# Linear attention followed by a top-2 mixture-of-experts layer with capacity

A Trainium2 kernel in raw Bass, and a series of changes to it. Each change is traced through the code, then its result is given.

The kernel handles eight sequences of 1024 tokens as a software pipeline. In step t the engines work on the neighbouring sequences t, t - 1 and t - 2, and a fixed head starts the first ones. The tensor engine makes K, Q, the attention state, the output projection, the router logits and the expert positions in eight named PSUM banks. The scalar engine does exponentials and copies, and the vector engine does statistics, normalisation, top-2 choice and placement. Tokens are then gathered by expert in chunks of 256 rows, multiplied through the two expert matrices as high and low parts, weighted and sent back. Everything is ordered by counting semaphores, and several SBUF tensors reuse the bytes of scratch that is already dead.

## The inputs

The reference program's inputs, by name, type and shape:

~~~text
L0_attn_x: float32 [8, 1024, 128]
L0_attn_w_qkv: float32 [384, 128]
L0_attn_w_out: float32 [128, 128]
L0_ffn_W_router: float32 [8, 128]
L0_ffn_b_router: float32 [8]
L0_ffn_experts_inter: float32 [8, 128, 512]
L0_ffn_experts_out: float32 [8, 512, 128]
~~~

## The kernel

This version passes the check below. Parts that the changes do not touch are left out, as marked.

~~~python
from contextlib import ExitStack
import concourse.bass as bass
from concourse import mybir
F32 = mybir.dt.float32
F32R = mybir.dt.float32r
BF16 = mybir.dt.bfloat16
I32 = mybir.dt.int32
U32 = mybir.dt.uint32
ALU = mybir.AluOpType
ACT = mybir.ActivationFunctionType
AX = mybir.AxisListType
P = 128
HEADS = 16
TOP = 2
LN_EPS = 1e-5
NORM_MIN = 1e-6
ON_QUEUE = 16
HEAD_WARM = (14, 8)
FAR = 16384.0
class Seq:
    def __init__(self, n, parity, half):
        self.n, self.u, self.half = n, parity, half
    @staticmethod
    def fixed(n):
        return Seq(n, n % 2, n // 2)
# ... lines 26 to 38 left out
    def __init__(self, eng, sem, per, first=0):
        self.eng, self.sem, self.per, self.first = eng, sem, per, first
    def begin(self, b):
        self.base, self.j = (b.n - self.first) * self.per, 0
# ... lines 43 to 47 left out
    def after(self, j):
        self.eng.wait_ge(self.sem, self.base + j)
    def link(self, ins):
        self.after(self.tick(ins))
    def end(self):
        assert self.j == self.per, (self.j, self.per)
def moe_layer(nc, x, w_qkv, w_out, w_router, b_router, w_inter, w_exp_out, out):
    NB, S, D = x.shape
    E, _, I = w_inter.shape
    TILES = S // P
    CH = 2
    TC = TILES // CH
    HD = D // HEADS
    CAP = -(-NB * S * 5 // (E * 4))
    ET = CAP // P
    PAIR = 2
    NCH = ET // PAIR
    IB = I // P
    PAY = D + 2 * E
    ROWS = NB * S * TOP
    ON = D + HEADS
    AHEAD = 2
    CHUNKS = E * NCH
    KEPT = 16
    EARLY = 4
    WIDE = 4
    COLD = (2, 3, 4)
    assert D == P and CAP % P == 0 and ET % PAIR == 0 and TC * P == 512
    x_v = x.rearrange("b (p t) d -> b p t d", p=P)
    out_v = out.rearrange("b (p t) d -> b p t d", p=P)
    shares = nc.dram_tensor("shares", [ROWS, D], F32).ap()
    shares_v = shares.rearrange("(b p t) d -> b p (t d)", b=NB, p=P)
    places = nc.dram_tensor("places", [E * CAP, PAY], F32).ap()
    blank_v = places.rearrange("(e p t) c -> e p (t c)", e=E, p=P)
    places_v = places.rearrange("(e m p t) c -> e m p (t c)", e=E, m=NCH, p=P)
    w2_v = w_exp_out.rearrange("e (c p) h -> e p c h", p=P)
    with ExitStack() as ctx:
        def sb(name, shape, dt=F32):
            return ctx.enter_context(nc.sbuf_tensor(name, shape, dt))
        def sem(name):
            return ctx.enter_context(nc.semaphore(name))
        bank = [ctx.enter_context(nc.psum_tensor(f"bank{i}", [P, 512], F32)) for i in range(8)]
        ident = sb("ident", [P, P])
        ident_bf = sb("ident_bf", [P, P], BF16)
        before = sb("before", [P, P], BF16)
        ones_bf = sb("ones_bf", [P, P], BF16)
# ... lines 94 to 98 left out
        w_t = sb("w_t", [P, 4, P])
        wr_t = sb("wr_t", [P, E])
        minus_one = sb("minus_one", [P, 1])
        pair_id = sb("pair_id", [P, NB, TILES])
# ... lines 103 to 106 left out
        gt_sb = sb("gt_sb", [P, D])
        kvn = sb("kvn", [P, ON])
        nrm = sb("nrm", [P, CH, TC * HEADS])
        rnrm = sb("rnrm", [P, CH, TC * HEADS])
        logit = sb("logit", [P, TILES, E])
        top_val = sb("top_val", [P, TILES, 8])
        top_idx = sb("top_idx", [P, TILES, 8], U32)
# ... lines 114 to 132 left out
        with nc.sbuf_tensor("pair_late", [P, NB - EARLY, TILES, TOP, D], F32) as pair_late:
# ... lines 134 to 136 left out
        with nc.sbuf_tensor("x1t", [P, CH, 512], F32) as x1t:
            pass
        rt_hl = [sb(f"rt_{h}", [P, 2, PAIR * P], F32R) for h in ("hi", "lo")]
        with nc.sbuf_tensor("w_raw", [P, 4, P], F32) as w_raw:
            pass
        with nc.sbuf_tensor("short", [P, NCH, E, NB - 1], F32) as short, \
                nc.sbuf_tensor("late", [P, NCH, E], F32) as late, \
                nc.sbuf_tensor("not_full", [P, NB - 1, E], F32) as not_full, \
                nc.sbuf_tensor("last_chunk", [P, NB - 1, E], F32) as last_chunk, \
                nc.sbuf_tensor("last_of", [P, NB - 1], F32) as last_of:
            pass
        yt = sb("yt", [P, 2, PAIR * P])
        with nc.sbuf_tensor("w1", [P, E, I], F32) as w1:
            pass
        hid_hl = [sb(f"hid_{h}", [P, 2, IB, PAIR * P], F32R) for h in ("hi", "lo")]
        with nc.sbuf_tensor("empty", [P, ET, PAY], F32) as empty, \
                nc.sbuf_tensor("zeros", [P, TILES * TOP * D], F32) as zeros, \
                nc.sbuf_tensor("wr_raw", [E, P], F32) as wr_raw, \
                nc.sbuf_tensor("wr_raw_t", [P, E], F32) as wr_raw_t, \
                nc.sbuf_tensor("ones_f", [P, P], F32) as ones_f, \
                nc.sbuf_tensor("centre", [P, P], F32) as centre:
            pass
        yo = sb("yo", [P, KEPT, PAIR, D])
        with nc.sbuf_tensor("pair_early", [P, EARLY, TILES, TOP, D], F32) as pair_early:
# ... lines 161 to 215 left out
        pair_summed, out_ready, out_stored = sem("pair_summed"), sem("out_ready"), sem("out_stored")
        b_t0, b_t1, b_k, b_q, b_g, b_o0, b_o1, b_y = bank
        o_bank = [b_o0, b_o1]
        def k_bank(s, c):
            return b_o0 if c == 1 and isinstance(s.n, int) and s.n == 0 else b_k
        b_t = [b_t0, b_t1]
        GT0, KV0 = 160, 320
        POS0 = TILES * E
        def run(eng, step, first, last, loop):
            def doer(b, t, last_t):
                def do(work, k, *part, first=0):
                    if t - k >= first and last_t - k < NB:
                        work(b.shift(-k), *part)
# ... lines 229 to 250 left out
        def pair(b):
            return pair_early[:, b] if b < EARLY else pair_late[:, b - EARLY]
        def w1_bank(e):
            return b_q if e % 2 else b_k
        block = ctx.enter_context(nc.Block())
        @block.sync
        def _(sp):
            def load_x(b):
                wait(sp, x_in[b.u], b.half * ON_QUEUE)
                sp.dma_start(xs[:, b.n, :, 0:D], x_v[b.n]).then_inc(x_in[b.u], ON_QUEUE)
# ... lines 261 to 263 left out
            sp.dma_start(wr_raw[:], w_router).then_inc(w_in, ON_QUEUE)
            sp.dma_start(bias_e[:], b_router.rearrange("(a e) -> a e", a=1).to_broadcast([P, E])).then_inc(wr_in, ON_QUEUE)
            load_x(Seq.fixed(1))
            with sp.Fori(1, NB // 2) as i:
# ... lines 268 to 272 left out
            def load_w2(e):
                wait(sp, w2_lo_ready, e - 1)
                sp.dma_start(w2[:, e % 2], w2_v[e]).then_inc(w2_in[e % 2], ON_QUEUE)
# ... lines 276 to 304 left out
        def _(pool):
# ... lines 306 to 326 left out
            g.iota(number_e[:], pattern=[[0, TILES], [1, E]], base=0, channel_multiplier=0,
                   allow_small_or_imprecise_dtypes=True).then_inc(const_done, 1)
            g.iota(base_e[:], pattern=[[0, TILES], [CAP, E]], base=int(FAR), channel_multiplier=0,
                   allow_small_or_imprecise_dtypes=True).then_inc(const_done, 1)
            g.iota(pair_id[:], pattern=[[TOP * S, NB], [TOP, TILES]], base=0, channel_multiplier=TOP * TILES,
                   allow_small_or_imprecise_dtypes=True).then_inc(payload_ids, 1)
            g.iota(limit[:], pattern=[[PAIR * P, NCH]], base=PAIR * P, channel_multiplier=0,
                   allow_small_or_imprecise_dtypes=True).then_inc(limits_set, 1)
            def arrived(b):
                pool.wait_ge(sent[b], TILES * TOP * ON_QUEUE)
                pool.sem_inc(landed, 1)
# ... lines 338 to 391 left out
            def settled(c):
                pool.wait_ge(shared[c % KEPT], (c // KEPT + 1) * (PAIR * ON_QUEUE))
                pool.sem_inc(stored, 1)
# ... lines 395 to 408 left out
        def _(pe):
            mm, turn = nc.tensor.matmul, nc.tensor.transpose
            pe.wait_ge(const_done, 8)
            pe.wait_ge(w_in, 3 * ON_QUEUE)
            for c in range(4):
                turn(b_t0[:, c * P:(c + 1) * P], w_raw[:, c, :], ident[:])
            turn(b_t1[:, 0:E], wr_raw[:], ident[0:E, 0:E]).then_inc(w_turned, 1)
            def plus_one(b_out):
                mm(b_out[:].rearrange("p (k n) -> p k n", n=P), ones_bf[0:1, :],
                   ones_bf[0:1, :].rearrange("p (a n) -> p a n", a=1).to_broadcast([1, TC, P]), start=True, stop=False)
            def turn_x(s, c):
                pe.wait_ge(xn_ready, s.n * CH + (c + 1))
                wait(pe, x1t_ready[c], s.n - 1)
                for k in range(TC):
                    ins = turn(b_t[c][:, k * P:(k + 1) * P], xn[:, s.u, c * TC + k, 0:D], ident[:])
                ins.then_inc(x_turned[c], 1)
            def make_k(s, c):
# ... lines 426 to 429 left out
                plus_one(b)
                for k in range(TC):
                    ins = mm(b[:, k * P:(k + 1) * P], xt[:, c, k * P:(k + 1) * P], w_t[:, 1, :],
                             start=False, stop=(k == TC - 1))
                ins.then_inc(k_made, 1)
            def make_q(s, c):
                pe.wait_ge(xt_ready[c], s.n + 1)
                wait(pe, phiq_ready, s.n * CH + c)
                plus_one(b_q)
                mm(b_q[:], w_t[:, 0, :], xt[:, c, :], start=False, stop=True).then_inc(q_made, 1)
            def make_g(s, c):
                pe.wait_ge(phik_ready, s.n * CH + (c + 1))
                if c == 0:
                    wait(pe, kvn_ready, s.n)
                for k in range(TC):
                    ins = mm(b_g[:, 0:D + 1], phik[:, c, k * P:(k + 1) * P], xn[:, s.u, c * TC + k, :],
                             start=(c == 0 and k == 0), stop=(c == 1 and k == TC - 1))
                ins.then_inc(g_made if c else g_half, 1)
            def turn_g(s):
                pe.wait_ge(g_kept, s.n + 1)
                turn(b_g[:, GT0:GT0 + P], g_sb[:, 0:D], ident[:]).then_inc(g_turned, 1)
            def make_kv(s):
                pe.wait_ge(gt_kept, s.n + 1)
                mm(b_g[:, KV0:KV0 + P], gt_sb[:], w_t[:, 2, :], start=True, stop=True).then_inc(kv_made, 1)
            def make_o(s, c):
                if c == 0:
                    pe.wait_ge(kvn_ready, s.n + 1)
                pe.wait_ge(phiq_ready, s.n * CH + (c + 1))
                wait(pe, o_ready, s.n * CH + c)
                for k in range(TC):
                    ins = mm(o_bank[k // 2][:, (k % 2) * 256:(k % 2) * 256 + ON],
                             phiqt[:, s.u, c, k * P:(k + 1) * P], kvn[:], start=True, stop=True)
                ins.then_inc(o_made, 1)
            def turn_o(s, c):
                pe.wait_ge(o_ready, s.n * CH + (c + 1))
                wait(pe, xt_ready[c], s.n + 2, NB)
                wait(pe, x1t_ready[c], s.n)
                for k in range(TC):
                    ins = turn(b_t[c][:, k * P:(k + 1) * P], on[:, c, k * P:(k + 1) * P], ident[:])
                ins.then_inc(o_turned[c], 1)
            def make_y(s, c):
# ... lines 471 to 473 left out
                else:
                    pe.wait_ge(x1_ready, s.n * CH + 1)
                for k in range(TC):
                    ins = mm(b_y[:, k * P:(k + 1) * P], ot[:, c, k * P:(k + 1) * P], w_t[:, 3, :],
                             start=True, stop=True)
                ins.then_inc(y_made, 1)
            def turn_x1(s, c):
                pe.wait_ge(x1_ready, s.n * CH + (c + 1))
                wait(pe, ot_ready[c], s.n + 1)
                for k in range(TC):
                    ins = turn(b_t[c][:, k * P:(k + 1) * P], xs[:, s.n, c * TC + k, 0:D], ident[:])
                ins.then_inc(x1_turned[c], 1)
            def route(s, c):
                pe.wait_ge(x1t_ready[c], s.n + 1)
                if c == 0:
                    pe.wait_ge(x1_ready, s.n * CH + CH)
                    pe.wait_ge(wr_centred, 1)
                for k in range(TC):
                    j = c * TC + k
                    ins = mm(b_y[:, j * WIDE * E:(j + 1) * WIDE * E].rearrange("p (a e) -> p a e", e=E),
                             x1t[:, c, k * P:(k + 1) * P],
                             wr_t[:].rearrange("p (a e) -> p a e", a=1).to_broadcast([P, WIDE, E]),
                             start=True, stop=True)
                if c == 1:
                    ins.then_inc(logits_made, 1)
            def positions(s):
                pe.wait_ge(mask_ready, s.n + 1)
                pos = b_y[:, POS0:2 * POS0].rearrange("p (t e) -> p t e", e=E)
                mm(pos, ones_bf[:], seen[:, s.n:s.n + 1, :].to_broadcast([P, TILES, E]),
                   start=True, stop=False)
                for j in range(TILES):
                    m = mask_bf[:, j:j + 1, :]
                    if j < TILES - 1:
                        mm(pos[:, j + 1:, :], ident_bf[:], m.to_broadcast([P, TILES - 1 - j, E]),
                           start=False, stop=False)
                    ins = mm(pos, before[:], m.to_broadcast([P, TILES, E]), start=False, stop=(j == TILES - 1))
                ins.then_inc(pos_made, 1)
            def centre_w1(e):
                if e == 0:
                    pe.wait_ge(w1_in, E * ON_QUEUE)
                    pe.wait_ge(centre_set, 1)
                    pe.wait_ge(phik_ready, NB * CH)
                elif e == 1:
                    pe.wait_ge(phiq_ready, NB * CH)
                wait(pe, w1_lo_ready, e - 1)
                mm(w1_bank(e)[:], centre[:], w1[:, e, :], start=True, stop=True).then_inc(w1_centred, 1)
            def count():
                pe.wait_ge(spots_ready, NB - 1)
                mm(b_g[:, 0:(NB - 1) * E], ones_bf[:], seen[:, 1:NB, :].rearrange("p b e -> p (b e)"),
                   start=True, stop=True).then_inc(counts_made, 1)
            def keep_clock(n, free):
                for k in range(n):
                    mm(free[:].rearrange("p (a n) -> p a n", n=P), ident_bf[:],
                       ident_bf[:].rearrange("p (a n) -> p a n", a=1).to_broadcast([P, TC, P]), start=True, stop=True)
            def head():
                a, b = Seq.fixed(0), Seq.fixed(1)
                turn_x(a, 0)
                turn_x(a, 1)
                make_k(a, 0)
                make_k(a, 1)
                make_q(a, 0)
                make_g(a, 0)
                make_q(a, 1)
                make_g(a, 1)
                turn_x(b, 0)
                keep_clock(6, b_o1)
                turn_g(a)
                turn_x(b, 1)
                make_kv(a)
                make_o(a, 0)
                make_k(b, 0)
                make_o(a, 1)
                turn_o(a, 0)
                make_y(a, 0)
                make_k(b, 1)
                turn_o(a, 1)
                make_y(a, 1)
                turn_x1(a, 0)
                make_q(b, 0)
                turn_x1(a, 1)
                route(a, 0)
                route(a, 1)
                make_g(b, 0)
                make_q(b, 1)
                make_g(b, 1)
                keep_clock(4, b_o1)
                positions(a)
            def step(do, t):
                if t == NB + 1:
                    count()
                do(turn_g, 1)
                do(turn_x1, 2, 1, first=1)
                do(route, 2, 0, first=1)
                if t == NB + 1:
                    centre_w1(7)
                do(make_kv, 1)
                do(route, 2, 1, first=1)
                if t in COLD:
                    keep_clock(6, b_o1)
                do(make_o, 1, 0)
                if t == NB:
                    centre_w1(0)
                do(turn_x, 0, 0)
                do(make_k, 0, 0)
                if t == NB:
                    keep_clock(5, b_t1)
                do(make_o, 1, 1)
                if t == NB:
                    centre_w1(1)
                do(turn_x, 0, 1)
                do(turn_o, 1, 0)
                if t == NB + 1:
                    keep_clock(10, b_o1)
                do(positions, 2, first=1)
                if t == NB:
                    centre_w1(2)
                    keep_clock(5, b_t1)
                    centre_w1(3)
                do(make_q, 0, 0)
                do(make_k, 0, 1)
                do(make_y, 1, 0)
                do(turn_o, 1, 1)
                if t == NB:
                    centre_w1(4)
                do(make_g, 0, 0)
                do(make_y, 1, 1)
                if t == NB:
                    centre_w1(5)
                do(make_q, 0, 1)
                do(make_g, 0, 1)
                do(turn_x1, 1, 0)
                if t == NB:
                    centre_w1(6)
            for k in range(HEAD_WARM[0]):
                turn(b_o1[:, 0:P], ident[:], ident[:])
            pe.wait_ge(w_kept, 1)
            mm(b_y[:, 0:E], ones_f[:], wr_raw_t[:], start=True, stop=True).then_inc(wr_summed, 1)
            for k in range(HEAD_WARM[1]):
                turn(b_o1[:, 0:P], ident[:], ident[:])
            head()
            run(pe, step, 2, NB + 1, (NB + 2, NB + 2))
            def products(out, weights, moving):
                terms = [(w[a], x[b]) for w, x in zip(weights, moving) for a, b in ((0, 0), (0, 1), (1, 0))]
                for j, (w, x) in enumerate(terms):
                    ins = mm(out, w, x, start=(j == 0), stop=(j == len(terms) - 1))
                return ins
            def turn_rows(c):
                e, v = c % E, c % 2
                pe.wait_ge(rows_in[e], (c // E + 1) * ON_QUEUE)
                wait(pe, rt_lo_ready, c - 1)
                for k in range(PAIR):
                    ins = turn(bank[v][:, k * P:(k + 1) * P], rows[:, e, k, 0:D], ident[:])
                ins.then_inc(r_turned, 1)
            def hidden(c):
                e, v = c % E, c % 2
                if c == 0:
                    keep_clock(8, b_o1)
                    pe.wait_ge(w1_lo_ready, E)
                if c == 1:
                    pe.wait_ge(needs_set, 1)
                pe.wait_ge(rt_lo_ready, c + 1)
                for i in range(IB):
                    ins = products(bank[2 + 2 * v + i // 2][:, (i % 2) * 256:(i % 2) * 256 + PAIR * P],
                                   [[w[:, e, i * P:(i + 1) * P] for w in w1_hl]], [[r[:, v, :] for r in rt_hl]])
                    if i % 2:
                        ins.then_inc(h_made, 1)
            def expert_out(c):
                e, v = c % E, c % 2
                if c == 0:
                    pe.wait_ge(w2_lo_ready, E)
                if c == 1:
                    pe.wait_ge(places_read, NB)
                pe.wait_ge(h_lo_ready, c * 2 + 2)
                wait(pe, yo_ready, c - 1)
# ... lines 648 to 658 left out
        def _(act):
            f = nc.scalar.activation
            def first_norm(s, c):
# ... lines 662 to 664 left out
                elif isinstance(s.n, int) and s.n == 0:
                    act.wait_ge(half_normed, 1)
                    act.sem_inc(xn_ready, 1)
                    return
                for j in range(c * TC, (c + 1) * TC):
                    ins = f(xn[:, s.u, j, 0:D], xs[:, s.n, j, 0:D], ACT.Identity,
                            bias=ln[:, s.u, 9, TILES + j:TILES + j + 1], scale=ln[:, s.u, 8, TILES + j:TILES + j + 1])
# ... lines 672 to 688 left out
            def keep_gt(s):
                act.wait_ge(g_turned, s.n + 1)
                nc.scalar.copy(gt_sb[:], b_g[:, GT0:GT0 + P]).then_inc(gt_kept, 1)
# ... lines 692 to 700 left out
            def keep_x1t(s, c):
                act.wait_ge(x1_turned[c], s.n + 1)
                wait(act, logits_made, s.n)
                nc.scalar.copy(x1t[:, c, :], b_t[c][:]).then_inc(x1t_ready[c], 1)
            def exp_logits(s):
                wait(act, mask_ready, s.n)
                act.wait_ge(shifted, s.n + 1)
                f(expo[:], expo[:], ACT.Exp).then_inc(exps, 1)
            def w1_hi(e):
                act.wait_ge(w1_centred, e + 1)
                nc.scalar.copy(w1_hl[0][:, e], w1_bank(e)[:]).then_inc(w1_hi_ready, 1)
# ... lines 712 to 715 left out
            def head():
                a, b, c = (Seq.fixed(n) for n in range(3))
                rough_root(a.shift(-AHEAD))
                first_norm(a, 0)
                keep_xt(a, 0)
                first_norm(a, 1)
                keep_xt(a, 1)
                rough_root(a.shift(1 - AHEAD))
                exp_k(a, 0)
                exp_k(a, 1)
                first_norm(b, 0)
                exp_q(a, 0)
                exp_q(a, 1)
                keep_xt(b, 0)
                first_norm(b, 1)
                keep_g(a)
                keep_gt(a)
                keep_xt(b, 1)
                exp_k(b, 0)
                keep_ot(a, 0)
                exp_k(b, 1)
                keep_ot(a, 1)
                keep_x1t(a, 0)
                exp_q(b, 0)
                keep_x1t(a, 1)
                rough_root(a)
                exp_q(b, 1)
                exp_logits(a)
                keep_g(b)
                keep_gt(b)
                first_norm(c, 0)
                keep_xt(c, 0)
                first_norm(c, 1)
                w2_hi(0)
            def step(do, t):
                do(exp_k, 1, 0)
                do(keep_xt, 1, 1)
                do(keep_ot, 2, 0)
                if t == NB + 1:
                    w1_hi(2)
                    w1_hi(3)
                do(exp_q, 1, 0)
                do(keep_ot, 2, 1)
                do(exp_k, 1, 1)
                if t == NB + 1:
                    w1_hi(4)
                    w1_hi(5)
                    w2_hi(7)
                do(exp_q, 1, 1)
                do(keep_g, 1)
                do(keep_x1t, 2, 0)
                do(rough_root, 2, first=-AHEAD)
                if t == NB + 1:
                    w1_hi(6)
                do(keep_gt, 1)
                do(keep_x1t, 2, 1)
                if t == NB + 1:
                    w1_hi(7)
                do(first_norm, 0, 0)
                do(exp_logits, 2)
                if t == NB:
                    w1_hi(0)
                    w1_hi(1)
                do(keep_xt, 0, 0)
                do(first_norm, 0, 1)
                if t <= NB:
                    w2_hi(t - 2)
# ... lines 783 to 791 left out
            def relu(c):
                v = c % 2
                for h in range(2):
                    act.wait_ge(h_made, c * 2 + h + 1)
                    if h == 0:
                        wait(act, e_made, c - 1)
                    f(hid_hl[0][:, v, 2 * h:2 * h + 2, :].rearrange("p i n -> p (i n)"), bank[2 + 2 * v + h][:],
                      ACT.Relu).then_inc(h_hi_ready, 1)
# ... lines 800 to 806 left out
        def _(dve):
# ... lines 808 to 819 left out
            o_links, choose_links, weigh_links, place_links = (
                Chain(dve, c, n) for c, n in ((o_chain, 4 * CH), (choose_chain, 4), (weigh_chain, 4), (place_chain, 4)))
            def first_stats(*numbers):
                for s in map(Seq.fixed, numbers):
                    dve.wait_ge(x_in[s.u], (s.half + 1) * ON_QUEUE)
                    for k in range(TILES):
                        ins = v.bn_stats(stats[:, s.n, TILES + k, :], xs[:, s.n, k, 0:D])
                    ins.then_inc(stats1_ready, 1)
# ... lines 828 to 854 left out
            def phi_k(s, c):
                dve.wait_ge(k_exp, s.n * CH + (c + 1))
                wait(dve, g_made if c else g_half, s.n)
                v.scalar_tensor_tensor(out=phik[:, c, :], in0=k_bank(s, c)[:], scalar=1.0, in1=kx[:, c, :],
                                       op0=ALU.max, op1=ALU.min).then_inc(phik_ready, 1)
            def phi_q(s, c):
                dve.wait_ge(q_exp, s.n * CH + (c + 1))
                wait(dve, o_made, (s.n - 1) * CH)
                v.scalar_tensor_tensor(out=phiqt[:, s.u, c, :], in0=b_q[:], scalar=1.0, in1=qx[:, c, :],
                                       op0=ALU.max, op1=ALU.min).then_inc(phiq_ready, 1)
            def mask_kv(s):
                dve.wait_ge(kv_made, s.n + 1)
                wait(dve, o_made, s.n * CH)
                v.tensor_tensor(kvn[:, 0:D], b_g[:, KV0:KV0 + P], head_mask[:].rearrange("p h j -> p (h j)"),
                                ALU.mult)
                v.tensor_scalar(kvn[:, D:ON], head_sel[:], g_sb[:, D:D + 1], None, ALU.mult).then_inc(kvn_ready, 1)
            def normalise_o(s, c):
                dve.wait_ge(o_made, s.n * CH + (c + 1))
                wait(dve, o_turned[c], s.n)
                ch = o_links
                if c == 0:
                    ch.begin(s)
                else:
                    ch.base, ch.j = s.n * ch.per, ch.per // 2
                def heads(h):
                    return slice(h * 2 * HEADS, (h + 1) * 2 * HEADS)
                floored = [ch.tick(v.tensor_scalar(
                    nrm[:, c, heads(h)].rearrange("p (k n) -> p k n", k=2),
                    o_bank[h][:].rearrange("p (k n) -> p k n", n=256)[:, :, D:ON], NORM_MIN, None, ALU.max))
                    for h in range(2)]
                inverse = []
                for h in range(2):
                    ch.after(floored[h])
                    inverse.append(ch.tick(v.reciprocal(rnrm[:, c, heads(h)], nrm[:, c, heads(h)])))
                for h in range(2):
                    ch.after(inverse[h])
                    src = o_bank[h][:].rearrange("p (k n) -> p k n", n=256)[:, :, 0:D]
                    r = rnrm[:, c, heads(h)].rearrange("p (k h a) -> p k h a", k=2, a=1)
                    ins = v.tensor_tensor(
                        on[:, c, h * 256:(h + 1) * 256].rearrange("p (k h j) -> p k h j", k=2, j=HD),
                        src.rearrange("p k (h j) -> p k h j", j=HD), r.to_broadcast([P, 2, HEADS, HD]), ALU.mult)
                ins.then_inc(o_ready, 1)
            def residual(s, c):
                dve.wait_ge(y_made, s.n * CH + (c + 1))
                half = xs[:, s.n, c * TC:(c + 1) * TC, 0:D]
                v.tensor_tensor(half, b_y[:].rearrange("p (t d) -> p t d", d=D), half, ALU.add).then_inc(x1_ready, 1)
                dve.wait_ge(x1_ready, s.n * CH + (c + 1))
                for k in range(TC):
                    ins = v.bn_stats(stats[:, s.n + AHEAD, c * TC + k, :], half[:, k, :])
                if c == CH - 1:
                    ins.then_inc(stats2_ready, 1)
            def bcast_e(m):
                return m[:].rearrange("p (a e) -> p a e", a=1).to_broadcast([P, TILES, E])
            def wide(m):
                return m.rearrange("p (t a) -> p t a", a=1).to_broadcast([P, TILES, E])
            def choose(s):
                dve.wait_ge(logits_made, s.n + 1)
                dve.wait_ge(ln_ready, s.n + (AHEAD + 1))
                ch = choose_links
                ch.begin(s)
                v.tensor_tensor(logit[:], b_y[:, 0:TILES * WIDE * E].rearrange("p (t e) -> p t e", e=WIDE * E)[:, :, 0:E],
                                wide(ln[:, s.u, 8, 0:TILES]), ALU.mult).then_inc(logits_kept, 1)
                dve.wait_ge(logits_kept, s.n + 1)
                ch.link(v.tensor_tensor(logit[:], logit[:], bcast_e(bias_e), ALU.add))
                for k in range(TILES):
                    ins = v.max(top_val[:, k, :], logit[:, k, :])
                ch.link(ins)
                v.tensor_tensor(expo[:], logit[:], top_val[:, :, 0:1].to_broadcast([P, TILES, E]),
                                ALU.subtract).then_inc(shifted, 1)
                for k in range(TILES):
                    ins = v.max_index(top_idx[:, k, :], top_val[:, k, :], logit[:, k, :])
                ch.link(ins)
                ch.link(v.tensor_tensor(
                    chosen[:], number_e[:].rearrange("p (a t) e -> p a t e", a=1).to_broadcast([P, TOP, TILES, E]),
                    top_idx[:, :, 0:TOP].rearrange("p t (k a) -> p k t a", a=1).to_broadcast([P, TOP, TILES, E]),
                    ALU.is_equal))
                ch.end()
                v.tensor_tensor(either[:], chosen[:, 0], chosen[:, 1], ALU.add)
            def weigh(s):
                dve.wait_ge(exps, s.n + 1)
                weight, number = xs[:, s.n, :, D:D + E], xs[:, s.n, :, D + E:PAY].bitcast(I32)
                ch = weigh_links
                ch.begin(s)
                summed = ch.tick(v.tensor_reduce(total[:, 0, :], expo[:], AX.X, ALU.add))
                v.tensor_tensor(number, chosen[:, 1], wide(pair_id[:, s.n, :]), ALU.add)
                ch.after(summed)
                ch.link(v.reciprocal(total[:, 1, :], total[:, 0, :]))
                ch.link(v.tensor_tensor(total[:, 2, :], total[:, 1, :], ln[:, s.u, 8, 0:TILES], ALU.mult))
                v.tensor_tensor(weight, expo[:], wide(total[:, 2, :]), ALU.mult)
                wait(dve, pos_made, s.n)
                v.scalar_tensor_tensor(out=mask_bf[:], in0=expo[:], scalar=0.0, in1=either[:],
                                       op0=ALU.is_gt, op1=ALU.mult).then_inc(mask_ready, 1)
                dve.wait_ge(mask_ready, s.n + 1)
                ch.link(v.scalar_tensor_tensor(out=base_m[:], in0=mask_bf[:], scalar=-FAR, in1=base_e[:],
                                               op0=ALU.mult, op1=ALU.add))
                ch.end()
            def find_places(s):
                dve.wait_ge(pos_made, s.n + 1)
                ch = place_links
                ch.begin(s)
                pos = b_y[:, POS0:2 * POS0].rearrange("p (t e) -> p t e", e=E)
                ch.tick(v.tensor_scalar(over[:], pos, float(CAP), FAR, ALU.is_ge, ALU.mult))
                v.tensor_tensor(place[:], pos, base_m[:], ALU.add).then_inc(places_read, 1)
                dve.wait_ge(places_read, s.n + 1)
                moved = ch.tick(v.tensor_tensor(place[:], place[:], over[:], ALU.add))
                v.tensor_reduce(taken[:], mask_bf[:].rearrange("p t e -> p e t"), AX.X, ALU.add)
                ch.after(moved)
                ch.link(v.tensor_tensor(
                    place_k[:].rearrange("p k t e -> p k (t e)"), chosen[:].rearrange("p k t e -> p k (t e)"),
                    place[:].rearrange("p (a t) e -> p a (t e)", a=1).to_broadcast([P, TOP, TILES * E]), ALU.mult))
                v.tensor_tensor(seen[:, s.n + 1], seen[:, s.n], taken[:], ALU.add)
                ch.link(v.tensor_reduce(choice[:], place_k[:], AX.X, ALU.add))
                ch.end()
                v.tensor_copy(spot[:, s.n], choice[:]).then_inc(spots_ready, 1)
            def keep_weights():
                dve.wait_ge(w_turned, 1)
                v.tensor_copy(w_t[:].rearrange("p c d -> p (c d)"), b_t0[:])
                v.tensor_copy(wr_raw_t[:], b_t1[:, 0:E])
                dve.wait_ge(const_done, 8)
                v.tensor_copy(ident_bf[:], ident[:]).then_inc(w_kept, 1)
                v.tensor_scalar(centre[:], ident[:], -1.0 / D, None, ALU.add).then_inc(centre_set, 1)
            def half_norm():
                dve.wait_ge(ln_ready, 1)
                for j in range(TC, TILES):
                    ins = v.tensor_scalar(xn[:, 0, j, 0:D], xs[:, 0, j, 0:D], ln[:, 0, 8, TILES + j:TILES + j + 1],
                                          ln[:, 0, 9, TILES + j:TILES + j + 1], ALU.mult, ALU.add)
                ins.then_inc(half_normed, 1)
            def centre_router():
                dve.wait_ge(wr_in, ON_QUEUE)
                dve.wait_ge(payload_ids, 1)
                dve.wait_ge(wr_summed, 1)
                v.scalar_tensor_tensor(out=wr_t[:], in0=b_y[:, 0:E], scalar=-1.0 / D, in1=wr_raw_t[:],
                                       op0=ALU.mult, op1=ALU.add).then_inc(wr_centred, 1)
            def head():
                a, b = Seq.fixed(0), Seq.fixed(1)
                first_stats(0)
                spread(a.shift(-AHEAD))
                keep_weights()
                newton(a.shift(-AHEAD))
                half_norm()
                first_stats(1)
                spread(a.shift(1 - AHEAD))
                newton(a.shift(1 - AHEAD))
                centre_router()
                phi_k(a, 0)
                phi_k(a, 1)
                first_stats(2)
                phi_q(a, 0)
                phi_q(a, 1)
                mask_kv(a)
                normalise_o(a, 0)
                phi_k(b, 0)
                normalise_o(a, 1)
                residual(a, 0)
                phi_k(b, 1)
                residual(a, 1)
                spread(a)
                phi_q(b, 0)
                newton(a)
                choose(a)
                phi_q(b, 1)
                weigh(a)
                find_places(a)
                first_stats(3)
            def low(out, x, hi):
                return v.tensor_tensor(out, x, hi.bitcast(F32), ALU.subtract)
            def w1_lo(e):
                dve.wait_ge(w1_hi_ready, e + 1)
                low(w1_hl[1][:, e], w1_bank(e)[:], w1_hl[0][:, e]).then_inc(w1_lo_ready, 1)
            def w2_lo(e):
                dve.wait_ge(w2_hi_ready, e + 1)
                low(w2_hl[1][:, e], w2[:, e % 2], w2_hl[0][:, e]).then_inc(w2_lo_ready, 1)
            def find_needs():
                dve.wait_ge(limits_set, 1)
                dve.wait_ge(counts_made, 1)
                v.tensor_tensor(
                    short[:], b_g[:, 0:(NB - 1) * E].rearrange("p (a b e) -> p a e b", a=1, e=E).to_broadcast([P, NCH, E, NB - 1]),
                    limit[:].rearrange("p (m a b) -> p m a b", a=1, b=1).to_broadcast([P, NCH, E, NB - 1]),
                    ALU.is_lt).then_inc(needs_chain, 1)
                dve.wait_ge(needs_chain, 1)
                v.tensor_reduce(late[:], short[:], AX.X, ALU.add).then_inc(needs_chain, 1)
                dve.wait_ge(needs_chain, 2)
                v.tensor_scalar(needs[:], late[:], 1.0, None, ALU.add).then_inc(needs_set, 1)
            def find_ends():
                v.tensor_reduce(last_chunk[:], short[:].rearrange("p m e b -> p b e m"), AX.X, ALU.add).then_inc(ends_chain, 1)
                v.memset(not_full[:, 0], 1.0)
                v.tensor_copy(not_full[:, 1:NB - 1], short[:, NCH - 1, :, 0:NB - 2].rearrange("p e b -> p b e"))
                dve.wait_ge(ends_chain, 1)
                v.tensor_scalar(last_chunk[:], last_chunk[:], 1.0, -float(E), ALU.max, ALU.mult).then_inc(ends_chain, 1)
                dve.wait_ge(ends_chain, 2)
                v.scalar_tensor_tensor(out=last_chunk[:], in0=last_chunk[:], scalar=float(CHUNKS + 1),
                                       in1=number_e[:, 0:NB - 1], op0=ALU.add, op1=ALU.add).then_inc(ends_chain, 1)
                dve.wait_ge(ends_chain, 3)
                v.tensor_tensor(last_chunk[:], last_chunk[:], not_full[:], ALU.mult).then_inc(ends_chain, 1)
                dve.wait_ge(ends_chain, 4)
                v.tensor_reduce(last_of[:], last_chunk[:], AX.X, ALU.max).then_inc(ends_chain, 1)
                dve.wait_ge(ends_chain, 5)
                v.tensor_scalar(ends[:], last_of[:], 1.0, None, ALU.max).then_inc(ends_set, 1)
            def step(do, t):
                if t == NB + 1:
                    find_needs()
                    w1_lo(6)
                do(mask_kv, 1)
                do(choose, 2, first=1)
                if t == NB + 1:
                    w1_lo(7)
                do(normalise_o, 1, 0)
                do(weigh, 2, first=1)
                do(phi_k, 0, 0)
                if t == NB:
                    w1_lo(0)
                if t == NB + 1:
                    w2_lo(7)
                    find_ends()
                do(find_places, 2, first=1)
                do(normalise_o, 1, 1)
                if t == NB:
                    w1_lo(1)
                do(residual, 1, 0)
                if t == NB:
                    w1_lo(2)
                    w1_lo(3)
                do(phi_q, 0, 0)
                do(phi_k, 0, 1)
                do(residual, 1, 1)
                do(spread, 1, first=-AHEAD)
                if t == NB:
                    w1_lo(4)
                do(phi_q, 0, 1)
                do(newton, 1, first=-AHEAD)
                if t in (2, 3):
                    first_stats(2 * t, 2 * t + 1)
                if t <= NB:
                    w2_lo(t - 2)
                if t == NB:
                    w1_lo(5)
            dve.wait_ge(ones_set, 1)
            head()
            run(dve, step, 2, NB + 1, (NB + 2, NB + 2))
            def split_rows(c):
                w = c % 2
                dve.wait_ge(rt_hi_ready, c + 1)
                low(rt_hl[1][:, w, :], bank[w][:, 0:PAIR * P], rt_hl[0][:, w, :]).then_inc(rt_lo_ready, 1)
            def relu(c):
                w = c % 2
                for h in range(2):
                    dve.wait_ge(h_hi_ready, c * 2 + h + 1)
                    hi, lo = (x[:, w, 2 * h:2 * h + 2, :].rearrange("p i n -> p (i n)") for x in hid_hl)
                    v.scalar_tensor_tensor(out=lo, in0=bank[2 + 2 * w + h][:], scalar=0.0, in1=hi.bitcast(F32),
                                           op0=ALU.max, op1=ALU.subtract).then_inc(h_lo_ready, 1)
            def weigh_out(c):
                e, w, r = c % E, c % 2, c % KEPT
                if c == 0:
                    dve.wait_ge(empty_stored, E * ON_QUEUE)
                    dve.wait_ge(zeros_stored, NB * ON_QUEUE)
                wait(dve, shared[r], c // KEPT * (PAIR * ON_QUEUE))
                dve.wait_ge(y_turned, c + 1)
                v.tensor_copy(row_tokens[:, r], rows[:, e, :, D + E + e:D + E + e + 1].rearrange("p t a -> p (t a)").bitcast(I32))
                for k in range(PAIR):
                    ins = v.tensor_scalar(yo[:, r, k, :], bank[6 + w][:, 256 + k * P:256 + (k + 1) * P],
                                          rows[:, e, k, D + e:D + e + 1], None, ALU.mult)
                ins.then_inc(yo_ready, 1)
            walk(split_rows, relu, lambda c: None, weigh_out)
# ... lines 1118 to 1123 left out
_INS = ["L0_attn_x", "L0_attn_w_qkv", "L0_attn_w_out", "L0_ffn_W_router", "L0_ffn_b_router",
        "L0_ffn_experts_inter", "L0_ffn_experts_out"]
_OUTS = [((8, 1024, 128), "float32")]
def kernel(**inputs):
# ... lines 1128 to 1133 left out
    for name in _INS:
        a = _np.ascontiguousarray(inputs[name])
        arrays[f"in_{name}_dram"] = a
        args.append(nc.dram_tensor(f"in_{name}_dram", a.shape, _mybir.dt.from_np(a.dtype), kind="ExternalInput").ap())
    for i, (shape, dtype) in enumerate(_OUTS):
        dt = _mybir.dt.from_np(_np.dtype(dtype))
        args.append(nc.dram_tensor(f"out_{i}_dram", shape, dt, kind="ExternalOutput").ap())
# ... lines 1141 to 1145 left out
~~~

## The check

Each version is built for the chip and then run in the instruction-level simulator with its race detector on. The run must end, and the outputs must be finite and agree with the reference within bounds. A version can fail by a data race (a PSUM bank conflict among them), a semaphore race, a deadlock, NaN or inf, wrong values, a read of memory that it has not written, or a refusal by the build. The simulator fills memory that was never written with NaN and refuses most reads of bytes that still belong to an earlier tile.

## Change 1, to the kernel above

~~~diff
--- before.py
+++ after.py
@@ -70,8 +70,6 @@
     CHUNKS = E * NCH
     KEPT = 16
     EARLY = 4
-    WIDE = 4
-    COLD = (2, 3, 4)
     assert D == P and CAP % P == 0 and ET % PAIR == 0 and TC * P == 512
     x_v = x.rearrange("b (p t) d -> b p t d", p=P)
     out_v = out.rearrange("b (p t) d -> b p t d", p=P)
@@ -490,9 +488,7 @@
                     pe.wait_ge(wr_centred, 1)
                 for k in range(TC):
                     j = c * TC + k
-                    ins = mm(b_y[:, j * WIDE * E:(j + 1) * WIDE * E].rearrange("p (a e) -> p a e", e=E),
-                             x1t[:, c, k * P:(k + 1) * P],
-                             wr_t[:].rearrange("p (a e) -> p a e", a=1).to_broadcast([P, WIDE, E]),
+                    ins = mm(b_y[:, j * E:(j + 1) * E], x1t[:, c, k * P:(k + 1) * P], wr_t[:],
                              start=True, stop=True)
                 if c == 1:
                     ins.then_inc(logits_made, 1)
@@ -521,10 +517,9 @@
                 pe.wait_ge(spots_ready, NB - 1)
                 mm(b_g[:, 0:(NB - 1) * E], ones_bf[:], seen[:, 1:NB, :].rearrange("p b e -> p (b e)"),
                    start=True, stop=True).then_inc(counts_made, 1)
-            def keep_clock(n, free):
+            def keep_clock(n):
                 for k in range(n):
-                    mm(free[:].rearrange("p (a n) -> p a n", n=P), ident_bf[:],
-                       ident_bf[:].rearrange("p (a n) -> p a n", a=1).to_broadcast([P, TC, P]), start=True, stop=True)
+                    mm(b_o1[:, ON:256], ident_bf[:], ident_bf[:, 0:256 - ON], start=True, stop=True)
             def head():
                 a, b = Seq.fixed(0), Seq.fixed(1)
                 turn_x(a, 0)
@@ -536,7 +531,6 @@
                 make_q(a, 1)
                 make_g(a, 1)
                 turn_x(b, 0)
-                keep_clock(6, b_o1)
                 turn_g(a)
                 turn_x(b, 1)
                 make_kv(a)
@@ -556,7 +550,6 @@
                 make_g(b, 0)
                 make_q(b, 1)
                 make_g(b, 1)
-                keep_clock(4, b_o1)
                 positions(a)
             def step(do, t):
                 if t == NB + 1:
@@ -568,26 +561,19 @@
                     centre_w1(7)
                 do(make_kv, 1)
                 do(route, 2, 1, first=1)
-                if t in COLD:
-                    keep_clock(6, b_o1)
                 do(make_o, 1, 0)
                 if t == NB:
                     centre_w1(0)
                 do(turn_x, 0, 0)
                 do(make_k, 0, 0)
-                if t == NB:
-                    keep_clock(5, b_t1)
                 do(make_o, 1, 1)
                 if t == NB:
                     centre_w1(1)
                 do(turn_x, 0, 1)
                 do(turn_o, 1, 0)
-                if t == NB + 1:
-                    keep_clock(10, b_o1)
                 do(positions, 2, first=1)
                 if t == NB:
                     centre_w1(2)
-                    keep_clock(5, b_t1)
                     centre_w1(3)
                 do(make_q, 0, 0)
                 do(make_k, 0, 1)
@@ -627,7 +613,6 @@
             def hidden(c):
                 e, v = c % E, c % 2
                 if c == 0:
-                    keep_clock(8, b_o1)
                     pe.wait_ge(w1_lo_ready, E)
                 if c == 1:
                     pe.wait_ge(needs_set, 1)
@@ -912,7 +897,7 @@
                 dve.wait_ge(ln_ready, s.n + (AHEAD + 1))
                 ch = choose_links
                 ch.begin(s)
-                v.tensor_tensor(logit[:], b_y[:, 0:TILES * WIDE * E].rearrange("p (t e) -> p t e", e=WIDE * E)[:, :, 0:E],
+                v.tensor_tensor(logit[:], b_y[:, 0:TILES * E].rearrange("p (t e) -> p t e", e=E),
                                 wide(ln[:, s.u, 8, 0:TILES]), ALU.mult).then_inc(logits_kept, 1)
                 dve.wait_ge(logits_kept, s.n + 1)
                 ch.link(v.tensor_tensor(logit[:], logit[:], bcast_e(bias_e), ALU.add))
~~~

The change drops every keep_clock call along with WIDE and COLD, has route write one E-column copy of the logits per tile into b_y, reads that layout in choose, and narrows keep_clock's own matmul. Two things are to be checked: whether choose's view of b_y matches the columns route writes, and whether every ordering on b_o1 and b_t1 is held by waits other than the removed matmuls.

`route` writes `b_y[:, j * E:(j + 1) * E]` for `j = c * TC + k`. With TILES = 8 and E = 8 that is columns 0 to 63, tile j at 8j. `choose` reads `b_y[:, 0:TILES * E]` split with `e=E`, the same columns tile by tile. It waits for `logits_made`, raised on the last matmul of `c == 1`. The Trainium skill's page "TensorE: Matmul & The Clock Gate" states that matmuls complete in program order, so chunk 0 is covered. `positions` writes columns 64 to 127 after `mask_ready`. The views match.

The removed `mm` lines carried no wait and no `then_inc`, so no count moves. `make_o` waits for `o_ready` at `s.n * CH + c`, the number of earlier `normalise_o` calls. Before its first write of `b_o0`, `make_g(a, 1)` has waited for `phik_ready` at 2, after `phi_k(a, 1)` read that bank, and `b_o1` has had no reader yet. `turn_x`, `turn_o` and `turn_x1` wait on `x1t_ready`, `xt_ready` or `ot_ready` before writing `b_t1`, and each fills all 512 columns. `normalise_o` reads columns 0 to 143 and 256 to 399, which `make_o` writes.

Verdict: it passes the check.

Result: the version passed the check.

## Change 2, on top of change 1

~~~diff
--- before.py
+++ after.py
@@ -517,9 +517,10 @@
                 pe.wait_ge(spots_ready, NB - 1)
                 mm(b_g[:, 0:(NB - 1) * E], ones_bf[:], seen[:, 1:NB, :].rearrange("p b e -> p (b e)"),
                    start=True, stop=True).then_inc(counts_made, 1)
-            def keep_clock(n):
+            def keep_clock(n, free):
                 for k in range(n):
-                    mm(b_o1[:, ON:256], ident_bf[:], ident_bf[:, 0:256 - ON], start=True, stop=True)
+                    mm(free[:].rearrange("p (a n) -> p a n", n=P), ident_bf[:],
+                       ident_bf[:].rearrange("p (a n) -> p a n", a=1).to_broadcast([P, TC, P]), start=True, stop=True)
             def head():
                 a, b = Seq.fixed(0), Seq.fixed(1)
                 turn_x(a, 0)
@@ -531,6 +532,7 @@
                 make_q(a, 1)
                 make_g(a, 1)
                 turn_x(b, 0)
+                keep_clock(6, b_o1)
                 turn_g(a)
                 turn_x(b, 1)
                 make_kv(a)
~~~

The change makes keep_clock write a full bank passed as an argument and calls it once in the tensor engine's head, six times over b_o1, between turn_x(b, 0) and turn_g(a). Two things are to be checked: whether b_o1 holds nothing still to be read when keep_clock overwrites all 512 columns, and whether ident_bf is written before keep_clock reads it.

`k_bank` puts the second K chunk of sequence 0 in `b_o0`, so that chunk is not in `b_o1`. Ahead of the new call the tensor engine has written `b_o1` in the warm-up lines `turn(b_o1[:, 0:P], ident[:], ident[:])`, whose result nothing reads. The first reader of `b_o1` is `normalise_o(a, 0)`, which waits for `o_made` at 1. `make_o(a, 0)` raises that count later on the same queue, after writing columns 0 to 143 and 256 to 399 with `start=True`. Those are all the columns that `normalise_o` takes, with ON = 144. The six writes fall where the bank holds nothing live.

`ident_bf` is filled by `v.tensor_copy(ident_bf[:], ident[:]).then_inc(w_kept, 1)` in `keep_weights`. The tensor engine passes `pe.wait_ge(w_kept, 1)` before it calls `head()`, so the operand is complete. The output is TC = 4 blocks of 128 fp32 columns, 512 in all, which is exactly one bank.

Verdict: it passes the check.

Result: the version passed the check.

## Change 3, to the kernel above

This one passes the check and is taken as given; a later change starts from it.

~~~diff
--- before.py
+++ after.py
@@ -71,7 +71,7 @@
     KEPT = 16
     EARLY = 4
     WIDE = 4
-    COLD = (2, 3, 4)
+    COLD = (2,)
     assert D == P and CAP % P == 0 and ET % PAIR == 0 and TC * P == 512
     x_v = x.rearrange("b (p t) d -> b p t d", p=P)
     out_v = out.rearrange("b (p t) d -> b p t d", p=P)
@@ -587,7 +587,6 @@
                 do(positions, 2, first=1)
                 if t == NB:
                     centre_w1(2)
-                    keep_clock(5, b_t1)
                     centre_w1(3)
                 do(make_q, 0, 0)
                 do(make_k, 0, 1)
@@ -627,7 +626,6 @@
             def hidden(c):
                 e, v = c % E, c % 2
                 if c == 0:
-                    keep_clock(8, b_o1)
                     pe.wait_ge(w1_lo_ready, E)
                 if c == 1:
                     pe.wait_ge(needs_set, 1)
@@ -1001,8 +999,11 @@
                 first_stats(2)
                 phi_q(a, 0)
                 phi_q(a, 1)
+                first_stats(3)
                 mask_kv(a)
+                first_stats(4)
                 normalise_o(a, 0)
+                first_stats(5)
                 phi_k(b, 0)
                 normalise_o(a, 1)
                 residual(a, 0)
@@ -1015,7 +1016,6 @@
                 phi_q(b, 1)
                 weigh(a)
                 find_places(a)
-                first_stats(3)
             def low(out, x, hi):
                 return v.tensor_tensor(out, x, hi.bitcast(F32), ALU.subtract)
             def w1_lo(e):
@@ -1053,21 +1053,23 @@
             def step(do, t):
                 if t == NB + 1:
                     find_needs()
+                    w2_lo(7)
                     w1_lo(6)
                 do(mask_kv, 1)
                 do(choose, 2, first=1)
                 if t == NB + 1:
                     w1_lo(7)
                 do(normalise_o, 1, 0)
+                if t == 2:
+                    first_stats(6)
                 do(weigh, 2, first=1)
                 do(phi_k, 0, 0)
                 if t == NB:
                     w1_lo(0)
-                if t == NB + 1:
-                    w2_lo(7)
-                    find_ends()
                 do(find_places, 2, first=1)
                 do(normalise_o, 1, 1)
+                if t == 2:
+                    first_stats(7)
                 if t == NB:
                     w1_lo(1)
                 do(residual, 1, 0)
@@ -1082,8 +1084,6 @@
                     w1_lo(4)
                 do(phi_q, 0, 1)
                 do(newton, 1, first=-AHEAD)
-                if t in (2, 3):
-                    first_stats(2 * t, 2 * t + 1)
                 if t <= NB:
                     w2_lo(t - 2)
                 if t == NB:
@@ -1097,6 +1097,8 @@
                 low(rt_hl[1][:, w, :], bank[w][:, 0:PAIR * P], rt_hl[0][:, w, :]).then_inc(rt_lo_ready, 1)
             def relu(c):
                 w = c % 2
+                if c == 0:
+                    find_ends()
                 for h in range(2):
                     dve.wait_ge(h_hi_ready, c * 2 + h + 1)
                     hi, lo = (x[:, w, 2 * h:2 * h + 2, :].rearrange("p i n -> p (i n)") for x in hid_hl)
~~~

## Change 4, on top of change 1

~~~diff
--- before.py
+++ after.py
@@ -70,6 +70,8 @@
     CHUNKS = E * NCH
     KEPT = 16
     EARLY = 4
+    WIDE = 4
+    COLD = (2, 3, 4)
     assert D == P and CAP % P == 0 and ET % PAIR == 0 and TC * P == 512
     x_v = x.rearrange("b (p t) d -> b p t d", p=P)
     out_v = out.rearrange("b (p t) d -> b p t d", p=P)
@@ -488,7 +490,9 @@
                     pe.wait_ge(wr_centred, 1)
                 for k in range(TC):
                     j = c * TC + k
-                    ins = mm(b_y[:, j * E:(j + 1) * E], x1t[:, c, k * P:(k + 1) * P], wr_t[:],
+                    ins = mm(b_y[:, j * WIDE * E:(j + 1) * WIDE * E].rearrange("p (a e) -> p a e", e=E),
+                             x1t[:, c, k * P:(k + 1) * P],
+                             wr_t[:].rearrange("p (a e) -> p a e", a=1).to_broadcast([P, WIDE, E]),
                              start=True, stop=True)
                 if c == 1:
                     ins.then_inc(logits_made, 1)
@@ -531,6 +535,7 @@
                 make_q(a, 1)
                 make_g(a, 1)
                 turn_x(b, 0)
+                keep_clock(24)
                 turn_g(a)
                 turn_x(b, 1)
                 make_kv(a)
@@ -550,6 +555,7 @@
                 make_g(b, 0)
                 make_q(b, 1)
                 make_g(b, 1)
+                keep_clock(16)
                 positions(a)
             def step(do, t):
                 if t == NB + 1:
@@ -561,19 +567,26 @@
                     centre_w1(7)
                 do(make_kv, 1)
                 do(route, 2, 1, first=1)
+                if t in COLD:
+                    keep_clock(24)
                 do(make_o, 1, 0)
                 if t == NB:
                     centre_w1(0)
                 do(turn_x, 0, 0)
                 do(make_k, 0, 0)
+                if t == NB:
+                    keep_clock(20)
                 do(make_o, 1, 1)
                 if t == NB:
                     centre_w1(1)
                 do(turn_x, 0, 1)
                 do(turn_o, 1, 0)
+                if t == NB + 1:
+                    keep_clock(40)
                 do(positions, 2, first=1)
                 if t == NB:
                     centre_w1(2)
+                    keep_clock(20)
                     centre_w1(3)
                 do(make_q, 0, 0)
                 do(make_k, 0, 1)
@@ -613,6 +626,7 @@
             def hidden(c):
                 e, v = c % E, c % 2
                 if c == 0:
+                    keep_clock(30)
                     pe.wait_ge(w1_lo_ready, E)
                 if c == 1:
                     pe.wait_ge(needs_set, 1)
@@ -897,7 +911,7 @@
                 dve.wait_ge(ln_ready, s.n + (AHEAD + 1))
                 ch = choose_links
                 ch.begin(s)
-                v.tensor_tensor(logit[:], b_y[:, 0:TILES * E].rearrange("p (t e) -> p t e", e=E),
+                v.tensor_tensor(logit[:], b_y[:, 0:TILES * WIDE * E].rearrange("p (t e) -> p t e", e=WIDE * E)[:, :, 0:E],
                                 wide(ln[:, s.u, 8, 0:TILES]), ALU.mult).then_inc(logits_kept, 1)
                 dve.wait_ge(logits_kept, s.n + 1)
                 ch.link(v.tensor_tensor(logit[:], logit[:], bcast_e(bias_e), ALU.add))
~~~

The change restores WIDE logits in route and choose and adds keep_clock calls in the head, the steps and hidden(0), all writing b_o1[:, ON:256]. Two things are to be checked: whether those writes at t == NB, around make_o(1, 1), stay clear of normalise_o's reads of b_o1, and whether choose has read the widened logits before positions writes b_y from POS0.

In step NB = 8, `make_o(7, 0)` fills `b_o0` and `b_o1` and raises `o_made` to 15. `normalise_o(7, 0)` waits for 15, then reads columns 128 to 143 and 384 to 399 of `b_o1` into `nrm`. Behind `make_o(7, 0)` the tensor queue holds `centre_w1(0)`, whose `phik_ready` count of 16 dates from step 7, and then `keep_clock(20)`, writing `b_o1[:, ON:256]` with no wait. The wait for `o_ready` at 15 sits in `make_o(7, 1)`, after those writes. Nothing orders them with the read. The columns are disjoint, but the Trainium skill's PSUM page says that different addresses in one bank and quadrant still collide, so a chip is harmed too.

The `keep_clock(20)` before `centre_w1(3)` meets `normalise_o(7, 1)` likewise, since `turn_o(7, 1)` with its wait for 16 follows it. It is later in both queues, so the first is met first.

`choose` takes the first 8 of each 32 columns that `route` writes. `positions` overwrites 64 to 127 only after `mask_ready`, which follows `logits_kept`. That place holds; `b_o1` races.

Verdict: it fails with a data race.

Result: the version failed with a data race.

~~~text
PsumBankConflict: PSUM bank conflict (core 0): DVE READ(bank6) and the earlier PE WRITE(bank6) both use PSUM bank 6, partitions 0-31, and nothing orders them: the earlier instruction is PE instruction #797 and engine DVE is only synchronized with PE instructions through #776. Two engines may not access one 2048-byte PSUM bank within the same 32-partition quadrant at the same time, reads included and whether or not their bytes overlap (here partitions 0-127 on PE and 0-127 on DVE): the bank is one single-ported RAM per partition and the hardware does not arbitrate. On trn2 the NEFF runs to completion and NRT reports TRAINIUM_NC_ERROR_TYPE_PSUM_COLLISION (NRT_EXEC_COMPLETED_WITH_ERR, code 1004), a colliding read can return corrupted data and a colliding Activation or DVE write is mostly dropped; measured for every pairing of a PE write, an Activation read or write and a DVE read or write in one block, clean across quadrants and across banks. Order the two with a semaphore wait, or put them on different banks. (neuron-cc's scheduler fences such pairs, in a pass concourse does not run; Tile serializes the accesses to each PSUM bank.)
[cut]
~~~

## Change 5, to the kernel above

~~~diff
--- before.py
+++ after.py
@@ -582,8 +582,6 @@
                     centre_w1(1)
                 do(turn_x, 0, 1)
                 do(turn_o, 1, 0)
-                if t == NB + 1:
-                    keep_clock(10, b_o1)
                 do(positions, 2, first=1)
                 if t == NB:
                     centre_w1(2)
~~~

The change removes the ten keep_clock matmuls on b_o1 that ran between turn_o and positions in step NB + 1. Two things are to be checked: whether positions for the last sequence is ordered by mask_ready alone, and whether the next writes to b_o1, in hidden(0) and expert_out(0), come after normalise_o's last read of that bank.

In step NB + 1 = 9, `turn_o` has no sequence left, so `positions(7)` follows `route(7, 1)` on the tensor queue. It waits for `mask_ready` at 8, which `weigh(7)` raises on its write of `mask_bf`. Before that, `choose(7)` read the logits from `b_y` and waited for `logits_kept` at 8. The reads of `b_y` in `residual` ended earlier, because `route(7, 0)` waits for `x1_ready` at 16. So no reader of `b_y` is left when columns 64 to 127 are written, and `mask_ready` suffices. The removed `mm` lines carried no wait and no `then_inc`.

`normalise_o(7, 1)` is the last attention reader of `b_o1` and raises `o_ready` to 16. `turn_o(7, 1)` in step 8 waits for `s.n * CH + (c + 1)`, which is 16, and stands ahead of all of step 9. The `keep_clock(8, b_o1)` in `hidden(0)` therefore writes a free bank. `expert_out(0)` is later still, since its wait for `h_lo_ready` at 2 depends on the `h_made` increments of `hidden(0)`. Both later writes follow that read.

Verdict: it passes the check.

Result: the version passed the check.

## Change 6, to the kernel above

~~~diff
--- before.py
+++ after.py
@@ -587,7 +587,6 @@
                 do(positions, 2, first=1)
                 if t == NB:
                     centre_w1(2)
-                    keep_clock(5, b_t1)
                     centre_w1(3)
                 do(make_q, 0, 0)
                 do(make_k, 0, 1)
~~~

The change removes the five keep_clock matmuls on b_t1 that ran between centre_w1(2) and centre_w1(3) in step NB. Two things are to be checked: whether centre_w1(3) is ordered against the readers of w1_bank by w1_lo_ready without them, and whether turn_o(1, 1) writes all of b_t1 that keep_ot reads, after keep_x1t has finished with the bank.

`w1_bank` gives `b_q` for odd experts, so `centre_w1(3)` overwrites what `centre_w1(1)` left. The readers of that product are `w1_hi(1)` on the scalar engine and `w1_lo(1)` on the vector engine. `centre_w1(3)` runs `wait(pe, w1_lo_ready, e - 1)`, that is 2, reached when `w1_lo(0)` and `w1_lo(1)` have finished. `w1_lo(1)` itself waits for `w1_hi_ready` at 2, so the scalar copy is done as well. The removed matmuls wrote another bank and carried no wait and no `then_inc`, so these counts stand as they were.

In step NB, `turn_o(7, 1)` is the `do(turn_o, 1, 1)` call. It transposes four blocks of 128 columns, `k * P:(k + 1) * P` for k = 0 to 3, and so writes all 512 columns of `b_t1`. No column that `keep_ot` can read depends on the removed writes. Before its transposes `turn_o(7, 1)` waits for `x1t_ready[c]` at `s.n`, that is 7. `keep_x1t` raises that count on its copy out of `b_t1`, so the copies of sequences 0 to 6 are over. The bank is free and then completely refilled.

Verdict: it passes the check.

Result: the version passed the check.

## Change 7, on top of change 3

~~~diff
--- before.py
+++ after.py
@@ -587,6 +587,7 @@
                 do(positions, 2, first=1)
                 if t == NB:
                     centre_w1(2)
+                    keep_clock(5, b_t1)
                     centre_w1(3)
                 do(make_q, 0, 0)
                 do(make_k, 0, 1)
@@ -626,6 +627,7 @@
             def hidden(c):
                 e, v = c % E, c % 2
                 if c == 0:
+                    keep_clock(8, b_o1)
                     pe.wait_ge(w1_lo_ready, E)
                 if c == 1:
                     pe.wait_ge(needs_set, 1)
~~~

The change puts back two keep_clock calls, five matmuls on b_t1 between centre_w1(2) and centre_w1(3) in step NB, and eight on b_o1 at the start of hidden(0). Two things are to be checked: whether keep_x1t has finished reading b_t1 when the first call writes it, and whether normalise_o's last read of b_o1 precedes the second call.

`turn_x1(6, 1)` fills `b_t1` near the start of step NB = 8, and `keep_x1t(6, 1)` copies it out and raises `x1t_ready[1]` to 7. `route(6, 1)` in the same step waits for `x1t_ready[c]` at `s.n + 1`, that is 7, ahead of `centre_w1(2)` on the tensor queue. `turn_x` has no sequence 8, and `turn_o(7, 0)` writes `b_t0`, so nothing to be read enters `b_t1` in between. The five matmuls write an idle bank, and `turn_o(7, 1)` later fills all 512 columns.

`normalise_o(7, 1)` is the last reader of `b_o1` before the expert part and raises `o_ready` to 16. `turn_o(7, 1)` waits for `s.n * CH + (c + 1)`, which is 16, in step 8, and `hidden(0)` comes after it on the same queue. The eight matmuls therefore follow that read. Among the printed lines the next reader is `weigh_out(0)` on `bank[6 + w]`, which waits for `y_turned` at 1. That needs `expert_out(0)`, which waits for `h_lo_ready` at 2 and so follows `hidden(0)`. Neither restored call waits or increments, so no count moves.

Verdict: it passes the check.

Result: the version passed the check.
